# A change to a kernel

A Trainium2 kernel in raw Bass. Each change is traced through the code before it is run; then its result is given, and at the end why.

## The inputs

From the reference program:

~~~python
kernel_name = 'mk_gnn_resnorm_d4_gnn_r32_1c2ccd'
~~~

The reference program's inputs, by name, type and shape:

~~~text
x: float32 [50000, 64]
src: int32 [50000]
dst: int32 [50000]
edge_type_8: int32 [50000]
edge_weight1: float32 [50000, 1]
L1_gnn_W: float32 [8, 64, 64]
L2_gnn_eW1: float32 [129, 128]
L2_gnn_eb1: float32 [128]
L2_gnn_eW2: float32 [128, 128]
L2_gnn_eb2: float32 [128]
L2_gnn_nW1: float32 [192, 128]
L2_gnn_nb1: float32 [128]
L2_gnn_nW2: float32 [128, 64]
L2_gnn_nb2: float32 [64]
L3_gnn_W1: float32 [64, 64]
L3_gnn_b1: float32 [64]
L3_gnn_W2: float32 [64, 64]
L3_gnn_b2: float32 [64]
L3_gnn_W_emb: float32 [64, 64]
L3_gnn_b_emb: float32 [64]
~~~

## The kernel

This version passes the check below. Parts that the changes do not touch are left out, as marked.

~~~python
import numpy as np
import concourse.bass as bass
from concourse import mybir
from contextlib import ExitStack
F32 = mybir.dt.float32
F16 = mybir.dt.float16
I32 = mybir.dt.int32
ALU = mybir.AluOpType
ACT = mybir.ActivationFunctionType
AX = mybir.AxisListType
P = 128
N = 50000
D = 64
HID = 128
REL = 8
QUAD = 4
QUADS = 98
ROUNDS = QUADS // 2
QE = QUAD * P
FULLQ = N // QE
RESTQ = N - FULLQ * QE
T = QUADS * QUAD
NR = P * T
PADKEY = NR - 1
NA = NR + P
CH = 28
CHUNKS = T // CH
CROUNDS = CHUNKS // 2
CW = CH * D
# ... lines 30 to 35 stand in the diff
def flip128(nc, out, a, ident):
    return nc.tensor.matmul(out, a, ident, is_transpose=True, start=True, stop=True)
def clear(nc, sems):
    with nc.Block() as block:
# ... lines 40 to 43 left out
def rounds(eng, count, body):
    body(0, True, False)
    with eng.Fori(1, count - 1) as i:
        body(i, False, False)
    body(count - 1, False, True)
def chunk_of(table, c):
    return table[0:NR, :].rearrange("(p t) f -> p (t f)", p=P)[:, bass.ds(c * CW, CW)]
# ... lines 51 to 55 left out
def edge_pass(nc, label, K, sources, key, sums, width, kind, zero=(), weights=None, degrees=False):
    ng = len(sources)
    nt = len(sums)
    with ExitStack() as ctx:
        def sb(name, shape, dt=F32):
            return ctx.enter_context(nc.sbuf_tensor(f"{label}_{name}", shape, dt))
        def ps(name, shape):
            return ctx.enter_context(nc.psum_tensor(f"{label}_{name}", shape, F32))
        sems = []
        def sem(name):
            sems.append(K["semaphore"](f"edge_{name}"))
            return sems[-1]
        def own_sem(name):
            return K["semaphore"](f"{label}_{name}")
        gidx = [[sb(f"gidx{g}_{h}", [P, QUAD], I32) for h in range(2)] for g in range(ng)]
        rows = [sb(f"rows{h}", [P, QUAD, D * ng]) for h in range(2)]
# ... lines 72 to 83 left out
        s_rows = [own_sem(f"rows{h}") for h in range(2)]
# ... lines 85 to 92 left out
        s_zero = sem("zero")
        s_turn = sem("turn")
        if kind == "rel":
            s_mask = sem("mask")
            s_z = sem("z")
# ... lines 98 to 104 stand in the diff
            s_ew = [sem(f"ew{h}") for h in range(2)]
            s_pt = sem("pt")
            s_ht = sem("ht")
            s_p1 = sem("p1")
            s_e1 = sem("e1")
# ... lines 110 to 113 left out
            e1 = sb("e1", [P, QE])
# ... lines 115 to 120 left out
        if degrees:
            s_hot = sem("hot")
            s_deg = sem("deg")
            s_root = sem("root")
            hot_high = [sb(f"hot_high{h}", [P, QUAD, P], F16) for h in range(2)]
            hot_low = [sb(f"hot_low{h}", [P, QUAD, T], F16) for h in range(2)]
# ... lines 127 to 133 left out
        def _(sp):
            def clear_piece(i):
                for table in zero:
                    flat = table.rearrange("(p t) f -> p (t f)", p=P)
                    piece = flat.shape[1] // (ROUNDS - 1)
                    sp.dma_start(flat[:, bass.ds(i * piece, piece)], K["zero"][:, 0:piece]).then_inc(s_zero, 16)
            def load_weights(q, h, part):
                sp.dma_start(ew[h][0:1, 0:part],
                             weights["ew"][bass.ds(q * QE, part)].rearrange("(a n) -> a n", a=1)
                             ).then_inc(s_ew[h], 16)
            def body(i, first, last):
                for h in range(2):
                    q = i * 2 + h
                    if kind == "mlp":
                        if not first:
                            sp.wait_ge(s_p1, q - 1)
                        load_weights(q, h, RESTQ if last and h == 1 else QE)
                    if zero and h == 1 and not last:
                        if not first:
                            sp.wait_ge(s_sum, q - 2)
                        clear_piece(i)
            if zero or kind == "mlp":
                rounds(sp, ROUNDS, body)
            if zero:
                sp.wait_ge(s_zero, 16 * len(zero) * (ROUNDS - 1))
        @block.gpsimd
        def _(pool):
# ... lines 161 to 166 left out
            def scatter_tile(q, h, j, first):
# ... lines 168 to 171 left out
                pool.sem_inc(s_turn, 1)
# ... lines 173 to 181 left out
            def body(i, first, last):
                for h in range(2):
# ... lines 184 to 188 left out
                    if not last:
                        pool.wait_ge(s_gidx, q + 3)
                        if kind == "rel":
                            pool.wait_ge(s_z, 4 * q + 4)
                        elif kind == "mlp":
                            pool.wait_ge(s_pt, q + 1)
                        else:
                            pool.wait_ge(s_sum, q + 1)
                        if not scatters:
                            pool.sem_inc(s_turn, 1)
# ... lines 199 to 212 left out
        def _(dve):
# ... lines 214 to 217 left out
            def hand_over(q, h, fresh):
# ... lines 219 to 222 left out
                if kind == "mlp":
# ... lines 224 to 228 left out
            def body(i, first, last):
                for h in range(2):
# ... lines 231 to 240 left out
                    nc.vector.tensor_tensor(same[h][:, :, :], p_key[h][:, :, :],
                                            bc(keys[h][:, :].unsqueeze(2), [P, QUAD, P]),
                                            ALU.is_equal).then_inc(s_same, 1)
                    dve.wait_ge(s_same, q + 1)
                    for j in range(QUAD):
                        if j:
                            dve.wait_ge(s_cnt, q * 7 + j)
                        nc.vector.tensor_tensor_reduce(
                            out=scratch[:, :], in0=same[h][:, j, :], in1=K["before"][:, :], scale=1.0,
                            scalar=0.0, op0=ALU.mult, op1=ALU.add, accum_out=earlier[:, j:j + 1]
                        ).then_inc(s_cnt, 1)
                    nc.vector.tensor_scalar(away[:, :], keys[h][:, :], -1.0, K["spare"][:, 0:1],
                                            ALU.mult, ALU.add).then_inc(s_cnt, 1)
                    dve.wait_ge(s_cnt, q * 7 + 5)
                    nc.vector.scalar_tensor_tensor(out=step[:, :], in0=earlier[:, :], scalar=0.5,
                                                   in1=away[:, :], op0=ALU.is_gt, op1=ALU.mult
                                                   ).then_inc(s_cnt, 1)
                    dve.wait_ge(s_cnt, q * 7 + 6)
                    nc.vector.tensor_tensor(target[h][:, :], step[:, :], keys[h][:, :], ALU.add
# ... lines 260 to 262 left out
                        stage_gather(q + 2, h)
                    if degrees:
                        if not first:
                            dve.wait_ge(s_deg, q - 1)
# ... lines 267 to 283 stand in the diff
                    if kind == "mlp":
                        dve.wait_ge(s_p2, q + 1)
                        if not (first and h == 0):
                            dve.wait_ge(s_e2, q)
                        nc.vector.tensor_tensor(biased[:, :, :], p_2[:, :, :],
                                                bc(weights["b2"][:, :].unsqueeze(1), [P, QUAD, HID]),
                                                ALU.add).then_inc(s_b2, 1)
                    if not (first and h == 0):
                        hand_over(q - 1, 1 - h, first)
            rounds(dve, ROUNDS, body)
            hand_over(QUADS - 1, 1, False)
            if degrees:
                dve.wait_ge(s_deg, QUADS)
                nc.vector.tensor_scalar(K["dinv"][:, :], p_deg[:, 0:T], 1.0, None, ALU.add).then_inc(s_root, 1)
# ... lines 298 to 300 left out
        def _(pe):
            def spread(h):
                for j in range(QUAD):
                    last = nc.tensor.matmul(p_key[h][:, j, :], bc(keys[h][:, j:j + 1], [P, P]),
                                            K["ident"][:, :], start=True, stop=True)
# ... lines 306 to 308 left out
            def body(i, first, last):
                for h in range(2):
# ... lines 311 to 317 left out
                    if kind == "mlp":
                        if not (first and h == 0):
                            pe.wait_ge(s_ht, q)
                        for j in range(QUAD):
                            last_mm = flip128(nc, p_t[:, j * P:(j + 1) * P], rows[h][:, j, :],
                                                          K["ident"][:, :])
                        last_mm.then_inc(s_pt, 1)
# ... lines 325 to 328 left out
                        nc.tensor.matmul(p_1[:, :], weights["W1"][:, :], ht[:, :], start=True, stop=False)
                        nc.tensor.matmul(p_1[:, :], weights["w1d"][:, :], ew[h][:, :], start=False,
# ... lines 331 to 334 left out
                        for j in range(QUAD):
                            last_mm = nc.tensor.matmul(p_2[:, j, :], e1[:, j * P:(j + 1) * P],
                                                       weights["W2"][:, :], start=True, stop=True)
# ... lines 338 to 342 left out
                    if kind == "rel":
                        def finish(j):
                            pe.wait_ge(s_ztb, 4 * q + j + 1)
                            for c in range(4):
                                mm = nc.tensor.matmul(p_sum[h][:, j, 0:D], ztb[j % 2][:, c, :],
                                                      weights["W"][:, c, :], start=c == 0, stop=c == 3)
                            return mm
                        for j in range(QUAD):
                            pe.wait_ge(s_z, 4 * q + j + 1)
                            if not (first and h == 0 and j < 2):
                                pe.wait_ge(s_ztb, 4 * q + j - 1)
# ... lines 354 to 360 stand in the diff
                                finish(j - 1)
                        finish(QUAD - 1).then_inc(s_sum, 1)
                    else:
                        if degrees:
                            pe.wait_ge(s_hot, q + 1)
                            for j in range(QUAD):
                                mm = nc.tensor.matmul(p_deg[:, 0:T], hot_high[h][:, j, :], hot_low[h][:, j, :],
# ... lines 368 to 370 left out
                        message = e2 if kind == "mlp" else rows[h]
# ... lines 372 to 375 left out
            rounds(pe, ROUNDS, body)
        @block.scalar
        def _(act):
            def hand_over(q, h, fresh):
# ... lines 380 to 382 left out
                nc.scalar.copy(total[h][:, :, :], p_sum[h][:, :, 0:width]).then_inc(s_total, 1)
            def body(i, first, last):
                for h in range(2):
                    q = i * 2 + h
                    if kind == "rel":
                        for j in range(QUAD):
                            act.wait_ge(s_zt, 4 * q + j + 1)
                            nc.scalar.copy(ztb[j % 2][:, :, :], p_zt[j % 2][:, :, :]).then_inc(s_ztb, 1)
                    if kind == "mlp":
                        act.wait_ge(s_pt, q + 1)
                        if not (first and h == 0):
                            act.wait_ge(s_p1, q)
                        nc.scalar.copy(ht[:, :], p_t[:, :]).then_inc(s_ht, 1)
# ... lines 396 to 398 left out
                        nc.scalar.activation(e1[:, :], p_1[:, :], ACT.Silu,
                                             bias=weights["b1"][:, 0:1]).then_inc(s_e1, 1)
# ... lines 401 to 404 left out
                    if kind != "mlp" and not (first and h == 0):
                        hand_over(q - 1, 1 - h, first)
            rounds(act, ROUNDS, body)
            if kind != "mlp":
                hand_over(QUADS - 1, 1, False)
            if degrees:
                act.wait_ge(s_root, 1)
# ... lines 412 to 418 stand in the diff
        sems = []
        def sem(name):
            sems.append(ctx.enter_context(nc.semaphore(f"pre_{name}")))
            return sems[-1]
        lists = (("src", src, PADKEY), ("dst", dst, PADKEY), ("rel", rel, 0))
# ... lines 424 to 427 left out
        highi = sb("highi", [P, QUAD, QUADS], I32)
        below = sb("below", [P, QUAD, QUADS])
        iotai = sb("iotai", [P, T], I32)
        iota16 = K["iota16"]
# ... lines 432 to 444 stand in the diff
        s_inc = sem("inc")
        s_const = sem("const")
        s_rawf = sem("rawf")
        s_pt = sem("pt")
        s_v = sem("v")
# ... lines 450 to 452 left out
        s_root = sem("root")
# ... lines 454 to 456 left out
        def _(pool):
            nc.gpsimd.memset(K["ident"][:, :], 0.0).then_inc(s_const, 1)
            nc.gpsimd.memset(K["before"][:, :], 1.0).then_inc(s_const, 1)
            pool.wait_ge(s_const, 2)
            nc.gpsimd.affine_select(out=K["ident"][:, :], in_=K["ident"][:, :],
                                    compare_op=ALU.not_equal, fill=1.0, base=0, pattern=[[-1, P]],
                                    channel_multiplier=1).then_inc(s_const, 1)
            nc.gpsimd.affine_select(out=K["before"][:, :], in_=K["before"][:, :],
                                    compare_op=ALU.is_gt, fill=0.0, base=0, pattern=[[-1, P]],
                                    channel_multiplier=1).then_inc(s_const, 1)
            nc.gpsimd.iota(iotai[:, :], [[1, T]], base=0, channel_multiplier=0).then_inc(s_const, 1)
# ... lines 468 to 493 stand in the diff
            for n in range(3):
                nc.vector.tensor_copy(rawf[n][:, :], raw[n][:, :]).then_inc(s_rawf, 1)
            dve.wait_ge(s_const, 6)
# ... lines 497 to 508 stand in the diff
                nc.vector.tensor_copy(K[name][:, :, :], p_t[n][:, :, 0:QUADS]).then_inc(s_v, 1)
                v += 1
                if n < 2:
                    nc.vector.tensor_copy(K[name + "i"][:, :, :], p_t[n][:, :, 0:QUADS]).then_inc(s_v, 1)
                    v += 1
                    dve.wait_ge(s_v, v)
                    nc.vector.tensor_scalar(highi[:, :, :], K[name][:, :, :], 1.0 / T, 0.5 / T,
                                            ALU.mult, ALU.add).then_inc(s_v, 1)
                    dve.wait_ge(s_v, v + 1)
                    nc.vector.tensor_copy(high[n][:, :, :], highi[:, :, :]).then_inc(s_v, 1)
                    dve.wait_ge(s_v, v + 2)
                    nc.vector.scalar_tensor_tensor(out=low[n][:, :, :], in0=high[n][:, :, :],
                                                   scalar=float(-T), in1=K[name][:, :, :],
                                                   op0=ALU.mult, op1=ALU.add).then_inc(s_v, 1)
                    dve.wait_ge(s_v, v + 3)
                    nc.vector.tensor_scalar(below[:, :, :], low[n][:, :, :], 0.0, None, ALU.is_lt
                                            ).then_inc(s_v, 1)
                    dve.wait_ge(s_v, v + 4)
                    nc.vector.tensor_tensor(high[n][:, :, :], high[n][:, :, :], below[:, :, :],
                                            ALU.subtract).then_inc(s_v, 1)
                    nc.vector.scalar_tensor_tensor(out=low[n][:, :, :], in0=below[:, :, :],
                                                   scalar=float(T), in1=low[n][:, :, :],
                                                   op0=ALU.mult, op1=ALU.add).then_inc(s_v, 1)
                    v += 6
            dve.wait_ge(s_v, v)
            def body(i, first, last):
                for h in range(2):
# ... lines 536 to 538 left out
                    one_hot(nc, K, high[0], low[0], bass.ds(q, 1), hot_high[h], hot_low[h]).then_inc(s_hot, 1)
            rounds(dve, ROUNDS, body)
            dve.wait_ge(s_deg, QUADS)
            nc.vector.tensor_scalar(present[:, :], p_deg[:, 0:T], 0.5, None, ALU.is_gt).then_inc(s_v, 1)
            nc.vector.tensor_scalar(K["dis"][:, :], p_deg[:, 0:T], 1.0, None, ALU.max).then_inc(s_max, 1)
# ... lines 544 to 550 stand in the diff
            for n in range(3):
                pe.wait_ge(s_rawf, n + 1)
                for j in range(QUAD):
                    mm = flip128(nc, p_t[n][:, j, 0:QUADS], rawf[n][:, j * P:(j + 1) * P],
                                             K["ident"][0:QUADS, 0:QUADS])
                mm.then_inc(s_pt, 1)
            def body(i, first, last):
                for h in range(2):
                    q = i * 2 + h
                    pe.wait_ge(s_hot, q + 1)
                    for j in range(QUAD):
                        mm = nc.tensor.matmul(p_deg[:, 0:T], hot_high[h][:, j, :], hot_low[h][:, j, :],
# ... lines 563 to 565 left out
            rounds(pe, ROUNDS, body)
        @block.scalar
        def _(act):
            for to, of in K["loads"]:
                act.dma_start(to, of).then_inc(s_weights, 16)
            act.wait_ge(s_max, 1)
# ... lines 572 to 581 stand in the diff
    with ExitStack() as ctx:
        def sb(name, shape, dt=F32):
            return ctx.enter_context(nc.sbuf_tensor(f"{label}_{name}", shape, dt))
        def ps(name, shape):
            return ctx.enter_context(nc.psum_tensor(f"{label}_{name}", shape, F32))
        sems = []
        def sem(name):
            sems.append(K["semaphore"](f"node_{name}"))
            return sems[-1]
        widths = [t.shape[1] for t in ins]
        got = [[sb(f"in{n}_{h}", [P, CH, w]) for h in range(2)] for n, w in enumerate(widths)]
# ... lines 593 to 598 stand in the diff
        s_done = sem("done")
        s_v = sem("v")
        s_w = sem("w")
        s_value = sem("value")
# ... lines 603 to 606 left out
        s_x3 = sem("x3")
        cent = sb("cent", [P, CH, D])
        sq = sb("sq", [P, CH, D])
        mean = sb("mean", [P, CH])
        var = sb("var", [P, CH])
        std = sb("std", [P, CH])
        rstd = sb("rstd", [P, CH])
        if dense:
            s_ones = sem("ones")
            s_z = sem("z")
            s_pt = sem("pt")
# ... lines 618 to 622 left out
            z = [sb(f"z{h}", [P, CH, D]) for h in range(2)] if conv else None
            flat_a = [sb(f"flat_a{n}", [P, QE]) for n in range(NQ)] if wide else None
            flat_x = [sb(f"flat_x{n}", [D + 1, QE]) for n in range(NQ)]
            p_a = [ps(f"p_a{b}", [P, QE]) for b in range(2)] if wide else None
            p_x = [ps(f"p_x{b}", [P, QE]) for b in range(2)]
            p_o = [ps(f"p_o{b}", [P, QUAD, P]) for b in range(2)]
            if kind == "mlp":
                u = [sb(f"u{b}", [P, QE]) for b in range(2)]
# ... lines 631 to 647 stand in the diff
                    of = result[n][h][:, :, :].rearrange("p t f -> p (t f)")
                    if kind != "conv2":
                        sp.dma_start(chunk_of(table, c), of).then_inc(s_out[h], 16)
                        continue
                    full, tail = table
                    to = full[0:LASTP * T, :].rearrange("(p t) f -> p (t f)", p=LASTP)
                    sp.dma_start(to[0:112, bass.ds(c * CW, CW)], of[0:112, :]).then_inc(s_out[h], 16)
# ... lines 655 to 677 stand in the diff
                             tail[0:LASTT, :].rearrange("(a n) f -> a (n f)", a=8)).then_inc(s_tail, 16)
                sp.wait_ge(s_tail, 16)
        @block.vector
        def _(dve):
            def scale_of(name, c):
                return bc(K[name][:, bass.ds(c * CH, CH)].unsqueeze(2), [P, CH, D])
            def before(i, k, first):
                c = i * 2 + k
                h = k % 2
# ... lines 687 to 693 stand in the diff
                    dve.wait_ge(s_v, 2 * c + 1)
                    nc.vector.tensor_tensor(v, v, scale_of("dis", c), ALU.mult).then_inc(s_v, 1)
# ... lines 696 to 718 stand in the diff
                if dense:
                    dve.wait_ge(s_o, (c + 1) * NQ)
                else:
                    dve.wait_ge(s_value, c + 1)
                nc.vector.tensor_reduce(mean[:, :], value[h][:, :, :], AX.X, ALU.add).then_inc(s_w, 1)
                dve.wait_ge(s_w, 3 * c + 1)
                nc.vector.tensor_scalar(mean[:, :], mean[:, :], 1.0 / D, None, ALU.mult).then_inc(s_w, 1)
                dve.wait_ge(s_w, 3 * c + 2)
                nc.vector.tensor_tensor(cent[:, :, :], value[h][:, :, :],
                                        bc(mean[:, :].unsqueeze(2), [P, CH, D]), ALU.subtract).then_inc(s_c, 1)
            def norm(i, h, first):
                c = i * 2 + h
                dve.wait_ge(s_sq, c + 1)
                nc.vector.tensor_reduce(var[:, :], sq[:, :, :], AX.X, ALU.add).then_inc(s_var, 1)
# ... lines 733 to 735 left out
                if not first:
                    dve.wait_ge(s_out[h], 16 * stores * i)
                op = nc.vector.tensor_tensor(result[0][h][:, :, :], cent[:, :, :],
                                             bc(rstd[:, :].unsqueeze(2), [P, CH, D]), ALU.mult)
                if kind == "mlp":
                    op.then_inc(s_x3, 1)
                    dve.wait_ge(s_x3, c + 1)
                    op = nc.vector.tensor_tensor(result[1][h][:, :, :], result[0][h][:, :, :],
                                                 scale_of("dinv", c), ALU.mult)
                op.then_inc(s_done, 1)
            if dense:
                for n in range(NQ):
                    op = nc.vector.memset(flat_x[n][D:D + 1, :], 1.0)
                op.then_inc(s_ones, 1)
# ... lines 750 to 760 stand in the diff
                        center(i, h)
                        if not dense and not (last and h == 1):
                            before(i, h + 1, first)
                        norm(i, h, first)
                    else:
                        dve.wait_ge(s_o, (c + 1) * NQ)
                        if not first:
# ... lines 768 to 775 stand in the diff
            def square(c):
                act.wait_ge(s_c, c + 1)
                nc.scalar.activation(sq[:, :, :], cent[:, :, :], ACT.Square).then_inc(s_sq, 1)
            def root(c):
                act.wait_ge(s_var, c + 1)
                nc.scalar.activation(std[:, :], var[:, :], ACT.Sqrt, scale=1.0 / D,
                                     bias=K["eps"][:, 0:1]).then_inc(s_std, 1)
            def to_sbuf(i, k, first):
                m, c, h, b, n = place(i, k)
                act.wait_ge(s_pt, m + 1)
                if not (first and k < NQ):
                    act.wait_ge(s_q, m + 1 - NQ)
                if wide:
                    w = D if kind == "conv2" else P
                    nc.scalar.copy(flat_a[n][0:w, :], p_a[b][0:w, :])
                nc.scalar.copy(flat_x[n][0:D, :], p_x[b][0:D, :]).then_inc(s_t, 1)
            def out_of(i, k, first):
                m, c, h, b, n = place(i, k)
                act.wait_ge(s_q, m + 1)
                if n == 0 and not (first and k < NS):
                    act.wait_ge(s_c if normed else s_done, c - 1)
                nc.scalar.activation(value[h][:, n * QUAD:(n + 1) * QUAD, :], p_o[b][:, :, 0:D],
                                     ACT.Relu if kind == "conv1" else ACT.Copy).then_inc(s_o, 1)
            def body(i, first, last):
                if not dense:
                    for h in range(2):
                        square(i * 2 + h)
                        root(i * 2 + h)
                    return
                for k in range(NS):
                    m, c, h, b, n = place(i, k)
                    if not (last and k == NS - 1):
                        to_sbuf(i, k + 1, first)
                    if kind == "mlp":
# ... lines 810 to 812 left out
                        nc.scalar.activation(u[b][:, :], p_1[b][:, :], ACT.Silu,
                                             bias=weights["b1"][:, 0:1]).then_inc(s_u, 1)
                    if not (first and k == 0):
                        out_of(i, k - 1, first)
                    if normed and not (first and h == 0):
                        if n == 3:
# ... lines 819 to 833 stand in the diff
                return
# ... lines 835 to 841 stand in the diff
                    pe.wait_ge(s_t, m - 1)
                pe.sem_inc(s_turn, 1)
                x_of = {"mlp": got[0], "conv1": z, "conv2": got[-1]}[kind]
                a_of = {"mlp": got[-1], "conv1": None, "conv2": z}[kind]
                for j in range(QUAD):
                    t = n * QUAD + j
                    if wide:
                        w = D if kind == "conv2" else P
                        flip128(nc, p_a[b][0:w, j * P:(j + 1) * P], a_of[h][:, t, :], K["ident"][:, :])
                    mm = flip128(nc, p_x[b][0:D, j * P:(j + 1) * P], x_of[h][:, t, :], K["ident"][:, :])
                mm.then_inc(s_pt, 1)
            def first_product(i, k, first):
# ... lines 854 to 857 left out
                nc.tensor.matmul(p_1[b][:, :], weights["Wa"][:, :], flat_a[n][:, :], start=True, stop=False)
                nc.tensor.matmul(p_1[b][:, :], weights["Wx"][:, :], flat_x[n][0:D, :], start=False,
                                 stop=True).then_inc(s_p, 1)
            def second_product(i, k, first):
                m, c, h, b, n = place(i, k)
                pe.wait_ge(s_t, m + 1)
                if kind == "mlp":
# ... lines 865 to 867 left out
                for j in range(QUAD):
                    part = slice(j * P, (j + 1) * P)
                    mm = nc.tensor.matmul(p_o[b][:, j, 0:D], flat_x[n][0:D + 1, part],
                                          weights["res"][0:D + 1, :], start=True, stop=not wide)
                    if kind == "mlp":
                        mm = nc.tensor.matmul(p_o[b][:, j, 0:D], u[b][:, part], weights["W2"][:, :],
                                              start=False, stop=True)
                    elif kind == "conv2":
                        mm = nc.tensor.matmul(p_o[b][:, j, 0:D], flat_a[n][0:D, part], weights["W2"][0:D, :],
                                              start=False, stop=True)
                mm.then_inc(s_q, 1)
            def body(i, first, last):
                for k in range(NS):
                    if not (last and k == NS - 1):
                        flip(i, k + 1, first)
                    if kind == "mlp":
# ... lines 884 to 890 left out
            rounds(pe, CROUNDS, body)
            if kind == "mlp":
# ... lines 893 to 895 left out
def gnn(nc, x, src, dst, rel, ew, W, eW1, eb1, eW2, eb2, nW1, nb1, nW2, nb2, W1, b1, W2, b2, We, be, out):
    def table(name, rows=NR, width=D):
        return nc.dram_tensor(name, [rows, width], F32, kind="Internal").ap()
    xp = table("x_padded")
    y0 = table("y0")
    x1 = table("x1")
    x2 = table("x2")
    x3 = table("x3")
    y3 = table("y3")
    y4 = table("y4")
    tail = table("out_tail", T)
    sums0 = [table(f"sums0_{n}", NA) for n in range(2)]
    sums1 = [table(f"sums1_{n}", NA) for n in range(2)]
    sums2 = [table("sums2", NA, HID)]
    sums3 = [table(f"sums3_{n}", NA) for n in range(2)]
    sums4 = [table(f"sums4_{n}", NA) for n in range(2)]
    with ExitStack() as ctx:
        def sb(name, shape, dt=F32):
            return ctx.enter_context(nc.sbuf_tensor(name, shape, dt))
        K = {name: sb(name, shape) for name, shape in (
            ("ident", [P, P]), ("before", [P, P]), ("iota", [P, T]), ("spare", [P, 1]), ("eps", [P, 1]),
            ("src", [P, QUAD, QUADS]), ("dst", [P, QUAD, QUADS]),
            ("rel", [P, QUAD, QUADS]), ("dis", [P, T]), ("dinv", [P, T]), ("zero", [P, PIECE]))}
# ... lines 919 to 924 left out
        K["iota16"] = sb("iota16", [P, T], F16)
        K["high_dst"] = sb("high_dst", [P, QUAD, QUADS])
        K["low_dst"] = sb("low_dst", [P, QUAD, QUADS])
        K["srci"] = sb("srci", [P, QUAD, QUADS], I32)
        K["dsti"] = sb("dsti", [P, QUAD, QUADS], I32)
        wrel = sb("wrel", [P, 4, D])
# ... lines 931 to 939 left out
        w1b = sb("w1b", [D + 1, D])
        w2 = sb("w2", [D, D])
        resn = sb("resn", [D + 1, D])
        rese = sb("rese", [D + 1, D])
        inc = sb("inc", [D + 1, D])
        K["residuals"] = (resn, rese, inc)
# ... lines 946 to 949 left out
        loads = ((wrel[:, :, :], W.rearrange("(c r) i h -> (r i) c h", r=2)), (we1[:, :], eW1[0:2 * D, :]),
                 (we1d[:, :], eW1[2 * D:2 * D + 1, :]), (we2[:, :], eW2), (be1[:, :], column(eb1)),
                 (be2[:, :], eb2.partition_broadcast(P)), (wnx[:, :], nW1[0:D, :]), (wna[:, :], nW1[D:D + HID, :]),
                 (wn2[:, :], nW2), (bn1[:, :], column(nb1)), (w1b[0:D, :], W1), (w1b[D:D + 1, :], row(b1)),
# ... lines 954 to 976 stand in the diff
def kernel(**inputs):
    import numpy as _np
    import concourse.bacc as _bacc
# ... lines 980 to 989 left out
    args.append(nc.dram_tensor("out_x", (N, D), F32, kind="ExternalOutput").ap())
# ... lines 991 to 993 left out
~~~

## The check

Each version is built for the chip and then run in the instruction-level simulator with its race detector on. The run must end, and the outputs must be finite and agree with the reference within bounds. A version can fail by a data race, a semaphore race, a deadlock, NaN or inf, wrong values, a read of memory that it has not written, or a refusal by the build. The simulator fills memory that was never written with NaN and refuses most reads of bytes that still belong to an earlier tile. The race detector takes semaphore waits and drains, with what follows from them, as order. Queue order serves between TensorE's matmuls and transposes, except in the row-tile case below; on another engine it does not order a compute instruction's write after an earlier compute instruction's read, whatever the distance. It also counts as data races, when nothing orders them, two engines on one PSUM bank and 32-partition quadrant, reads included; two matmuls from different row tiles of one tiling mode into one bank and quadrant; and two Pool instructions in which different Q7 cores both read or both write the same 16 partitions, the cores being counted from each operand's start partition. A wait on an engine's compute instruction covers its earlier compute instructions. Most reads of SBUF or PSUM bytes last written under another tensor's name are refused, padding included.

## Change 1, to the kernel above

~~~diff
--- before.py
+++ after.py
@@ -30,6 +30,9 @@
 LASTP = P - 1
 LASTT = N - LASTP * T
 EPS = 1e-5
+XPARTS = 8
+XC = T // XPARTS
+XW = XC * D
 PIECE = NA * D // P // 8
 def bc(ap, shape):
     return ap.to_broadcast(shape)
@@ -98,7 +101,7 @@
             s_zt = sem("zt")
             s_ztb = sem("ztb")
             mask = [sb(f"mask{h}", [P, QUAD, REL]) for h in range(2)]
-            z = [sb(f"z{h}", [P, REL, D]) for h in range(2)]
+            z = [sb(f"z{j}", [P, REL, D]) for j in range(QUAD)]
             ztb = [sb(f"ztb{h}", [P, QUAD, P]) for h in range(2)]
             p_zt = [ps(f"p_zt{h}", [P, QUAD, P]) for h in range(2)]
         if kind == "mlp":
@@ -267,17 +270,15 @@
                         one_hot(nc, K, K["high_dst"], K["low_dst"], bass.ds(q, 1), hot_high[h], hot_low[h]
                                 ).then_inc(s_hot, 1)
                     if kind == "rel":
-                        if not first:
-                            dve.wait_ge(s_zt, 4 * q - 4)
                         nc.vector.tensor_tensor(mask[h][:, :, :],
                                                 bc(K["iota"][:, 0:REL].unsqueeze(1), [P, QUAD, REL]),
                                                 bc(K["rel"][:, :, q].unsqueeze(2), [P, QUAD, REL]),
                                                 ALU.is_equal).then_inc(s_mask, 1)
                         dve.wait_ge(s_mask, q + 1)
                         for j in range(QUAD):
-                            if not (first and h == 0 and j < 2):
-                                dve.wait_ge(s_zt, 4 * q + j - 1)
-                            nc.vector.tensor_tensor(z[j % 2][:, :, :],
+                            if not (first and h == 0):
+                                dve.wait_ge(s_zt, 4 * q + j - 3)
+                            nc.vector.tensor_tensor(z[j][:, :, :],
                                                     bc(rows[h][:, j, :].unsqueeze(1), [P, REL, D]),
                                                     bc(mask[h][:, j, :].unsqueeze(2), [P, REL, D]),
                                                     ALU.mult).then_inc(s_z, 1)
@@ -354,7 +355,7 @@
                             for c in range(4):
                                 mm = nc.tensor.matmul(
                                     p_zt[j % 2][:, c, :],
-                                    z[j % 2][:, 2 * c:2 * c + 2, :].rearrange("p r f -> p (r f)"),
+                                    z[j][:, 2 * c:2 * c + 2, :].rearrange("p r f -> p (r f)"),
                                     same[h][:, j, :], start=True, stop=True)
                             mm.then_inc(s_zt, 1)
                             if j:
@@ -412,7 +413,7 @@
                 nc.scalar.activation(K["dinv"][:, :], K["dinv"][:, :], ACT.Sqrt).then_inc(s_root, 1)
         inner.close()
         clear(nc, sems)
-def prepare(nc, K, src, dst, rel, x, xp, sums):
+def prepare(nc, K, src, dst, rel, x, xp, y0, sums):
     with ExitStack() as ctx:
         def sb(name, shape, dt=F32):
             return ctx.enter_context(nc.sbuf_tensor(f"pre_{name}", shape, dt))
@@ -432,13 +433,16 @@
         sparei = sb("sparei", [P, 1], I32)
         hot_high = [sb(f"hot_high{h}", [P, QUAD, P], F16) for h in range(2)]
         hot_low = [sb(f"hot_low{h}", [P, QUAD, T], F16) for h in range(2)]
-        root = sb("root", [P, T])
+        xall = sb("xall", [P, T, D])
         present = sb("present", [P, T])
         p_t = [ctx.enter_context(nc.psum_tensor(f"pre_p_t{k}", [P, QUAD, P], F32)) for k in range(3)]
         p_deg = ctx.enter_context(nc.psum_tensor("pre_p_deg", [P, 512], F32))
         s_padded = sem("padded")
         s_raw = sem("raw")
         s_x = sem("x")
+        s_xp = sem("xp")
+        s_y = sem("y")
+        s_y0 = sem("y0")
         s_zero = sem("zero")
         s_clear = sem("clear")
         s_weights = sem("weights")
@@ -468,26 +472,37 @@
             nc.gpsimd.iota(sparei[:, :], [[1, 1]], base=NR, channel_multiplier=1).then_inc(s_const, 1)
         @block.sync
         def _(sp):
-            sp.wait_ge(s_padded, 3)
+            sp.wait_ge(s_padded, 4)
             for n, (_, a, _) in enumerate(lists):
                 sp.dma_start(raw[n][0:96, :], a[0:96 * QE].rearrange("(q e) -> q e", e=QE)).then_inc(s_raw, 16)
                 sp.dma_start(raw[n][96:97, :], a[96 * QE:97 * QE].rearrange("(q e) -> q e", e=QE)).then_inc(s_raw, 16)
                 sp.dma_start(raw[n][97:98, 0:RESTQ], a[97 * QE:N].rearrange("(q e) -> q e", q=1)).then_inc(s_raw, 16)
-            sp.dma_start(xp[0:N, :].rearrange("(a n) f -> a (n f)", a=16),
-                         x.rearrange("(a n) f -> a (n f)", a=16)).then_inc(s_x, 16)
-            sp.wait_ge(s_zero, 1)
-            sp.dma_start(xp[N:NR, :].rearrange("(a n) f -> a (n f)", a=16),
-                         K["zero"][0:16, 0:(NR - N) // 16 * D]).then_inc(s_x, 16)
+            full = x[0:LASTP * T, :].rearrange("(p t) f -> p (t f)", p=LASTP)
+            rows = xall[:, :, :].rearrange("p t f -> p (t f)")
+            for a in range(0, T * D, XW):
+                for p0, p1 in ((0, 112), (112, LASTP)):
+                    sp.dma_start(rows[p0:p1, a:a + XW], full[p0:p1, a:a + XW]).then_inc(s_x, 16)
+            sp.dma_start(rows[LASTP:P, 0:LASTT * D],
+                         x[LASTP * T:N, :].rearrange("(a n) f -> a (n f)", a=1)).then_inc(s_x, 16)
+            sp.wait_ge(s_x, 16 * (2 * XPARTS + 1))
+            to = xp.rearrange("(p t) f -> p (t f)", p=P)
+            for n in range(XPARTS):
+                sp.dma_start(to[:, n * XW:(n + 1) * XW], rows[:, n * XW:(n + 1) * XW]).then_inc(s_xp, 16)
             for table in sums:
                 flat = table.rearrange("(p t) f -> p (t f)", p=P)
                 for a in range(0, flat.shape[1], PIECE):
                     sp.dma_start(flat[:, a:a + PIECE], K["zero"][:, :]).then_inc(s_clear, 16)
-            sp.wait_ge(s_x, 32)
+            to = y0.rearrange("(p t) f -> p (t f)", p=P)
+            for n in range(XPARTS):
+                sp.wait_ge(s_y, n + 1)
+                sp.dma_start(to[:, n * XW:(n + 1) * XW], rows[:, n * XW:(n + 1) * XW]).then_inc(s_y0, 16)
+            sp.wait_ge(s_y0, 16 * XPARTS)
             sp.wait_ge(s_clear, 16 * len(sums) * (NA * D // P // PIECE))
         @block.vector
         def _(dve):
             for n, (_, _, pad) in enumerate(lists):
                 nc.vector.memset(raw[n][:, :], pad).then_inc(s_padded, 1)
+            nc.vector.memset(xall[96:P, LASTT:T, :], 0.0).then_inc(s_padded, 1)
             nc.vector.memset(K["zero"][:, :], 0.0).then_inc(s_zero, 1)
             nc.vector.memset(K["eps"][:, :], EPS)
             dve.wait_ge(s_raw, 16 * 9)
@@ -497,12 +512,6 @@
             nc.vector.tensor_copy(K["iota"][:, :], iotai[:, :])
             nc.vector.tensor_copy(iota16[:, :], iotai[:, :])
             nc.vector.tensor_copy(K["spare"][:, :], sparei[:, :])
-            resn, rese, inc = K["residuals"]
-            nc.vector.tensor_copy(resn[0:D, :], K["ident"][0:D, 0:D])
-            nc.vector.tensor_copy(inc[0:D, :], K["ident"][0:D, 0:D]).then_inc(s_inc, 1)
-            dve.wait_ge(s_inc, 1)
-            dve.wait_ge(s_weights, 16 * len(K["loads"]))
-            nc.vector.tensor_tensor(rese[:, :], rese[:, :], inc[:, :], ALU.add)
             v = 0
             for n, name in enumerate(("src", "dst", "rel")):
                 dve.wait_ge(s_pt, n + 1)
@@ -544,7 +553,19 @@
             dve.wait_ge(s_root, 1)
             nc.vector.reciprocal(K["dis"][:, :], K["dis"][:, :]).then_inc(s_v, 1)
             dve.wait_ge(s_v, v + 2)
-            nc.vector.tensor_tensor(K["dis"][:, :], K["dis"][:, :], present[:, :], ALU.mult)
+            nc.vector.tensor_tensor(K["dis"][:, :], K["dis"][:, :], present[:, :], ALU.mult).then_inc(s_v, 1)
+            dve.wait_ge(s_v, v + 3)
+            dve.wait_ge(s_xp, 16 * XPARTS)
+            for n in range(XPARTS):
+                part = xall[:, n * XC:(n + 1) * XC, :]
+                nc.vector.tensor_tensor(part, part, bc(K["dis"][:, n * XC:(n + 1) * XC].unsqueeze(2), [P, XC, D]),
+                                        ALU.mult).then_inc(s_y, 1)
+            resn, rese, inc = K["residuals"]
+            nc.vector.tensor_copy(resn[0:D, :], K["ident"][0:D, 0:D])
+            nc.vector.tensor_copy(inc[0:D, :], K["ident"][0:D, 0:D]).then_inc(s_inc, 1)
+            dve.wait_ge(s_inc, 1)
+            dve.wait_ge(s_weights, 16 * len(K["loads"]))
+            nc.vector.tensor_tensor(rese[:, :], rese[:, :], inc[:, :], ALU.add)
         @block.tensor
         def _(pe):
             pe.wait_ge(s_const, 6)
@@ -572,10 +593,10 @@
             nc.scalar.activation(K["dis"][:, :], K["dis"][:, :], ACT.Sqrt).then_inc(s_root, 1)
         inner.close()
         clear(nc, sems)
-def node_pass(nc, label, K, kind, ins, outs, weights=None):
+def node_pass(nc, label, K, kind, ins, outs, weights=None, copy=None):
     dense = kind in ("mlp", "conv1", "conv2")
     conv = kind in ("conv1", "conv2")
-    normed = kind not in ("scale", "conv1")
+    normed = kind != "conv1"
     wide = kind in ("mlp", "conv2")
     NQ = CH // QUAD
     NS = 2 * NQ
@@ -593,6 +614,7 @@
         result = [[sb(f"out{n}_{h}", [P, CH, D]) for h in range(2)] for n in range(len(outs))]
         value = [sb(f"value{h}", [P, CH, D]) for h in range(2)]
         s_in = [sem(f"in{h}") for h in range(2)]
+        s_late = [sem(f"late{h}") for h in range(2)]
         s_out = [sem(f"out{h}") for h in range(2)]
         s_turn = sem("turn")
         s_tail = sem("tail")
@@ -631,17 +653,19 @@
                 p_1 = [ps(f"p_1{b}", [P, QE]) for b in range(2)]
         inner = ctx.enter_context(ExitStack())
         block = inner.enter_context(nc.Block())
-        stores = 3 if kind == "conv2" else len(outs)
+        stores = 3 if kind == "conv2" else len(outs) + (copy is not None)
+        late = 1 if kind == "conv2" else 0
+        early = len(ins) - late
         def place(i, k):
             return i * NS + k, i * 2 + k // NQ, (k // NQ) % 2, k % 2, k % NQ
         @block.sync
         def _(sp):
-            def load(c, h):
-                for n, table in enumerate(ins):
+            def load(c, h, of, signal):
+                for n in of:
                     w = widths[n]
                     sp.dma_start(got[n][h][:, :, :].rearrange("p t f -> p (t f)"),
-                                 table[0:NR, :].rearrange("(p t) f -> p (t f)", p=P)[:, bass.ds(c * (CH * w), CH * w)]
-                                 ).then_inc(s_in[h], 16)
+                                 ins[n][0:NR, :].rearrange("(p t) f -> p (t f)", p=P)[:, bass.ds(c * (CH * w), CH * w)]
+                                 ).then_inc(signal[h], 16)
             def store(c, h):
                 sp.wait_ge(s_done, c + 1)
                 for n, table in enumerate(outs):
@@ -655,23 +679,36 @@
                     sp.dma_start(to[112:LASTP, bass.ds(c * CW, CW)], of[112:LASTP, :]).then_inc(s_out[h], 16)
                     sp.dma_start(tail.rearrange("(a t) f -> a (t f)", a=1)[:, bass.ds(c * CW, CW)],
                                  of[LASTP:P, :]).then_inc(s_out[h], 16)
-            load(0, 0)
+                if copy is not None:
+                    sp.dma_start(chunk_of(copy, c), of).then_inc(s_out[h], 16)
+            load(0, 0, range(early), s_in)
+            load(0, 0, range(early, len(ins)), s_late)
+            if copy is not None:
+                sp.dma_start(copy[NR:NA, :], K["zero"][:, 0:D]).then_inc(s_tail, 16)
             def body(i, first, last):
                 for h in range(2):
                     c = i * 2 + h
                     if not (last and h == 1):
                         if not (first and h == 0):
-                            if dense:
+                            if kind == "mlp":
                                 sp.wait_ge(s_pt, c * NQ)
+                            elif conv:
+                                sp.wait_ge(s_z, c)
                             else:
                                 sp.wait_ge(s_value, c)
-                        load(c + 1, 1 - h)
+                        load(c + 1, 1 - h, range(early), s_in)
+                        if late:
+                            if not (first and h == 0):
+                                sp.wait_ge(s_pt, c * NQ)
+                            load(c + 1, 1 - h, range(early, len(ins)), s_late)
                     if not (first and h == 0):
                         store(c - 1, 1 - h)
             rounds(sp, CROUNDS, body)
             store(CHUNKS - 1, 1)
             for h in range(2):
                 sp.wait_ge(s_out[h], 16 * stores * CROUNDS)
+            if copy is not None:
+                sp.wait_ge(s_tail, 16)
             if kind == "conv2":
                 full, tail = outs[0]
                 sp.dma_start(full[LASTP * T:N, :].rearrange("(a n) f -> a (n f)", a=8),
@@ -687,7 +724,7 @@
                 g = [got[n][h][:, :, :] for n in range(len(ins))]
                 if kind == "mlp":
                     return
-                dve.wait_ge(s_in[h], 16 * len(ins) * (i + k // 2 + 1))
+                dve.wait_ge(s_in[h], 16 * early * (i + k // 2 + 1))
                 if kind == "norm0":
                     v = value[h][:, :, :]
                     nc.vector.tensor_tensor(v, g[1], g[2], ALU.add).then_inc(s_v, 1)
@@ -696,23 +733,13 @@
                     dve.wait_ge(s_v, 2 * c + 2)
                     nc.vector.tensor_tensor(v, v, g[0], ALU.add).then_inc(s_value, 1)
                 elif kind == "norm":
-                    v = value[h][:, :, :]
-                    nc.vector.tensor_tensor(v, g[1], g[2], ALU.add).then_inc(s_v, 1)
-                    dve.wait_ge(s_v, c + 1)
-                    nc.vector.tensor_tensor(v, v, g[0], ALU.add).then_inc(s_value, 1)
-                elif kind == "scale":
-                    if not (first and k < 2):
-                        dve.wait_ge(s_out[h], 16 * stores * i)
-                    nc.vector.tensor_tensor(result[0][h][:, :, :], g[0], scale_of("dis", c), ALU.mult
-                                            ).then_inc(s_value, 1)
+                    nc.vector.tensor_tensor(value[h][:, :, :], g[0], g[1], ALU.add).then_inc(s_value, 1)
                 else:
                     if not (first and k < 2):
                         dve.wait_ge(s_pt, (c - 1) * NQ)
                     v = z[h][:, :, :]
                     nc.vector.tensor_tensor(v, g[0], g[1], ALU.add).then_inc(s_v, 1)
-                    dve.wait_ge(s_v, 2 * c + 1)
-                    nc.vector.tensor_tensor(v, v, g[2], ALU.add).then_inc(s_v, 1)
-                    dve.wait_ge(s_v, 2 * c + 2)
+                    dve.wait_ge(s_v, c + 1)
                     nc.vector.tensor_tensor(v, v, scale_of("dinv", c), ALU.mult).then_inc(s_z, 1)
             def center(i, h):
                 c = i * 2 + h
@@ -750,11 +777,6 @@
             def body(i, first, last):
                 for h in range(2):
                     c = i * 2 + h
-                    if kind == "scale":
-                        before(i, h, first)
-                        dve.wait_ge(s_value, c + 1)
-                        dve.sem_inc(s_done, 1)
-                        continue
                     if conv and not (last and h == 1):
                         before(i, h + 1, first)
                     if normed:
@@ -768,8 +790,7 @@
                             dve.wait_ge(s_out[h], 16 * stores * i)
                         nc.vector.tensor_tensor(result[0][h][:, :, :], value[h][:, :, :],
                                                 scale_of("dinv", c), ALU.mult).then_inc(s_done, 1)
-            if kind != "scale":
-                before(0, 0, True)
+            before(0, 0, True)
             rounds(dve, CROUNDS, body)
         @block.scalar
         def _(act):
@@ -819,15 +840,14 @@
                             square(c - 1)
                         if n == 5:
                             root(c - 1)
-            if kind != "scale":
-                if dense:
-                    to_sbuf(0, 0, True)
-                rounds(act, CROUNDS, body)
-                if dense:
-                    out_of(CROUNDS - 1, NS - 1, False)
-                    if normed:
-                        square(CHUNKS - 1)
-                        root(CHUNKS - 1)
+            if dense:
+                to_sbuf(0, 0, True)
+            rounds(act, CROUNDS, body)
+            if dense:
+                out_of(CROUNDS - 1, NS - 1, False)
+                if normed:
+                    square(CHUNKS - 1)
+                    root(CHUNKS - 1)
         @block.tensor
         def _(pe):
             if not dense:
@@ -835,7 +855,10 @@
             def flip(i, k, first):
                 m, c, h, b, n = place(i, k)
                 if n == 0:
-                    pe.wait_ge(s_in[h], 16 * len(ins) * (i + k // NS + 1))
+                    if kind == "mlp":
+                        pe.wait_ge(s_in[h], 16 * early * (i + k // NS + 1))
+                    if late:
+                        pe.wait_ge(s_late[h], 16 * late * (i + k // NS + 1))
                     if conv:
                         pe.wait_ge(s_z, c + 1)
                 if not (first and k < 2):
@@ -954,23 +977,20 @@
                  (w2[:, :], W2), (resn[D:D + 1, :], row(nb2)), (rese[0:D, :], We), (rese[D:D + 1, :], row(b2)),
                  (inc[D:D + 1, :], row(be)))
         K["loads"] = loads
-        prepare(nc, K, src, dst, rel, x, xp, sums0)
-        node_pass(nc, "n0", K, "scale", [xp], [y0])
-        edge_pass(nc, "e0", K, [(y0, K["dsti"])], K["src"], sums0, D, "plain", zero=sums1,
-                  degrees=True)
-        node_pass(nc, "n1", K, "norm0", [xp] + sums0, [x1])
-        edge_pass(nc, "e1", K, [(x1, K["srci"])], K["dst"], sums1, D, "rel", zero=sums2,
-                  weights={"W": wrel})
-        node_pass(nc, "n2", K, "norm", [x1] + sums1, [x2])
+        prepare(nc, K, src, dst, rel, x, xp, y0, sums0)
+        edge_pass(nc, "e0", K, [(y0, K["dsti"])], K["src"], sums0, D, "plain", zero=sums1[1:], degrees=True)
+        node_pass(nc, "n1", K, "norm0", [xp] + sums0, [x1], copy=sums1[0])
+        edge_pass(nc, "e1", K, [(x1, K["srci"])], K["dst"], sums1, D, "rel", zero=sums2, weights={"W": wrel})
+        node_pass(nc, "n2", K, "norm", sums1, [x2])
         edge_pass(nc, "e2", K, [(x2, K["srci"]), (x2, K["dsti"])], K["src"], sums2, HID, "mlp",
-                  zero=sums3,
+                  zero=sums3[1:],
                   weights={"W1": we1, "w1d": we1d, "W2": we2, "b1": be1, "b2": be2, "ew": ew})
-        node_pass(nc, "n3", K, "mlp", [x2] + sums2, [x3, y3],
+        node_pass(nc, "n3", K, "mlp", [x2] + sums2, [x3, y3], copy=sums3[0],
                   weights={"Wx": wnx, "Wa": wna, "W2": wn2, "b1": bn1, "res": resn})
-        edge_pass(nc, "e3", K, [(y3, K["srci"])], K["dst"], sums3, D, "plain", zero=sums4)
-        node_pass(nc, "n4", K, "conv1", sums3 + [y3], [y4], weights={"res": w1b})
+        edge_pass(nc, "e3", K, [(y3, K["srci"])], K["dst"], sums3, D, "plain", zero=sums4[1:])
+        node_pass(nc, "n4", K, "conv1", sums3, [y4], copy=sums4[0], weights={"res": w1b})
         edge_pass(nc, "e4", K, [(y4, K["srci"])], K["dst"], sums4, D, "plain")
-        node_pass(nc, "n5", K, "conv2", sums4 + [y4, x3], [(out, tail)], weights={"W2": w2, "res": rese})
+        node_pass(nc, "n5", K, "conv2", sums4 + [x3], [(out, tail)], weights={"W2": w2, "res": rese})
 _INS = ["x", "src", "dst", "edge_type_8", "edge_weight1", "L1_gnn_W", "L2_gnn_eW1", "L2_gnn_eb1",
         "L2_gnn_eW2", "L2_gnn_eb2", "L2_gnn_nW1", "L2_gnn_nb1", "L2_gnn_nW2", "L2_gnn_nb2",
         "L3_gnn_W1", "L3_gnn_b1", "L3_gnn_W2", "L3_gnn_b2", "L3_gnn_W_emb", "L3_gnn_b_emb"]
~~~

### Trace

1. The diff, hunk by hunk.
 - Constants XPARTS=8, XC=49, XW=3136.
 - Edge pass "rel": z goes from two buffers to four, the `s_zt` waits change, the mask wait goes, and TensorE reads z[j].
 - `prepare`: takes y0; drops `root`, adds `xall` [128,392,64] and semaphores `s_xp`, `s_y`, `s_y0`.
 - `prepare`, SP: x goes through `xall` to xp and y0; the old `s_zero` wait and the padding store go.
 - `prepare`, DVE: one more memset, the residual block moved to the end, and eight scaled products added.
 - `node_pass`: kind "scale" removed, `s_late` and `copy` added, load waits split, norm and conv sums shortened.
 - `gnn`: some sums tables are now seeded by `copy` instead of zeros.

2. z buffers. The product for (q, j) waits `s_zt` at 4q+j-3. TensorE's increment for (q-1, j) is number 4(q-1)+j+1 = 4q+j-3. At q=1, j=0 that is 1; at q=97, j=3 it is 388, which is tile 387 and belongs to q=96, j=3. Each z[j] is therefore free when it is rewritten. Growth is 4 KiB, small.

3. mask. With the wait on 4q-4 gone, is mask[h] overwritten while products of q-2 still read it? The last product of q-1 waited `s_zt` at 4(q-1)+3-3 = 4q-4, which is the last tile of q-2; TensorE had waited `s_z` for that tile. DVE's earlier reads are therefore behind a wait, and the suspicion closes.

4. `xall` space and shape. It takes 392·64·4 = 100352 bytes per partition. The visible neighbours (K's tables with zero at 12576 bytes, raw, hot) are some tens of KiB, so the sum is well short of the Trainium skill's figure of about 208 KiB usable. The memset covers partitions 96 to 127 from t=216, a legal quadrant start.

5. `xall` load. SP waits `s_padded` at 4: three raw memsets and the `xall` memset. The loads over partitions 96 to 126 are thus ordered after the zero fill. Counting `s_x`: 8 column pieces × 2 partition ranges = 16, plus one tail of 216 rows, gives 17 DMAs, 272, and the wait is `16 * (2 * XPARTS + 1)` = 272. Every DMA must have landed. Partition 127 has rows 0 to 215 from x and the rest zero, so all of xp is defined.

6. `xall` scaling in place. DVE waits `s_v` at v+3: present, reciprocal, product make three. It then waits `s_xp` at 128, all eight xp stores. SP waits `s_y` at n+1 before each y0 store. Reads and writes of `xall` are ordered on both sides.

7. The clearing loop that follows the xp stores: `sp.dma_start(flat[:, a:a + PIECE], K["zero"][:, :]).then_inc(s_clear, 16)`. Who writes K["zero"], and what orders that before these reads? The writer is `nc.vector.memset(K["zero"][:, :], 0.0).then_inc(s_zero, 1)` on DVE. Before the change `sp.wait_ge(s_zero, 1)` stood on SP ahead of the loop. That line is removed together with the padding store, and no other wait on `s_zero` appears in the SP block, which the hunk prints in full up to the end.

8. Does another wait imply it? SP's waits before the loop are `s_padded` at 4 and `s_x` at 272. The fourth `s_padded` increment belongs to the `xall` memset, which DVE issues immediately before the K["zero"] memset. A wait covers earlier instructions of that engine, not the next one. The `s_x` increments come from DMAs that SP itself issued after `s_padded`, and DVE takes no part in them. The first later SP wait on DVE is `s_y`, after all the clears have been issued. So no path runs from the memset to the DMA reads.

9. Does time help? The clears come after about 13 MB of traffic in and the xp stores being issued, so the memset has very likely finished and the bytes would be zero. The check, however, takes only semaphore waits and drains, with what follows from them, as order between a DMA's read and another engine's write. The Trainium skill's overview likewise says the engines run in parallel and synchronise only through semaphores. The memset write and the DMA read of K["zero"] stay unordered on every schedule.

10. `node_pass` loads. For conv, the early load of chunk c+1 waits `s_z` at c, so chunk c-1's sum has read the same half. The late load of x3 waits `s_pt` at 7c, so the flips of chunk c-1 are done. `late` is 1 only for conv2; flip waits `s_late[h]` at 16 per round. In "mlp", early is 2 and the flip waits 32 per round. Conv now increments `s_v` once per chunk and waits c+1. These agree.

11. `copy`. After the loop over outs, `of` is the last result: x1 in n1, y3 in n3, y4 in n4, which are the seeds the dropped addends need. `stores` counts it, so results are not rewritten early. Rows NR to NA get zeros with `s_tail` at 16. The edge pass zeroes only `sums[1:]`, so no table is left unseeded. By n1 the K["zero"] memset is behind the block end of `prepare`.

12. Residual block. K["ident"] is behind `s_const` at 6, and the added rows are behind `s_weights`; the first reader is in a later pass. Closed.

13. Weighing. Buffers, counts and seeds hold everywhere else. The one fault is the lost wait on `s_zero`: the DMA reads of K["zero"] in `prepare` have no order after DVE's memset. It is met in the first block, before any value is compared, and depends on no schedule. The forecast is a data race reported on K["zero"].

Verdict before the run: it fails with a data race (chance of passing: 4 in 100).

### Result

The version failed with a data race.

~~~text
RaceCondition: Single-core race (core 0)
READ(zero) without proper synchronization with prior op WRITE(zero) which is DVE instruction #5, but this READ is only synchronized with DVE instructions through #4. The current op is SDMA packets on HWDGE queue of SP (qSPDynamicHW) engines 0,1,2,3,4,5,6,7,8,9,10,11,12,13,14,15 (#34 on engine 0).
Prior Instruction I-139 : DVE Memset out=[dt.float32@zero_set:[[3144, 128], [1, 3144]]] mode=Const constant=0  update:S[pre_zero]++1
Current Instruction I-99 :  SP DMACopy out=[dt.float32@sums0_0_set:[[25152, 128], [1, 3144]]] in=[dt.float32@zero_set:[[3144, 128], [1, 3144]]] queue=qSPDynamicHW mode=Copy oob_is_err=True cce_op=AluOpType.bypass single_packet=False ant_dge_precooked=True  update:S[pre_clear]+=16
~~~

## Trying a fix

Steps 7 and 8 found this fault. DVE instruction #5 is the memset of K["zero"], the one increment of pre_zero; the read is synchronized only through #4, the xall memset counted by `s_padded`. SP needs its dropped `s_zero` wait back before the clearing loop.

~~~diff
--- before.py
+++ after.py
@@ -489,4 +489,5 @@
             for n in range(XPARTS):
                 sp.dma_start(to[:, n * XW:(n + 1) * XW], rows[:, n * XW:(n + 1) * XW]).then_inc(s_xp, 16)
+            sp.wait_ge(s_zero, 1)
             for table in sums:
                 flat = table.rearrange("(p t) f -> p (t f)", p=P)
~~~

The restored wait puts every clearing DMA after the only memset that increments `s_zero`. DVE reaches that memset without waiting for anything, so no deadlock arises. The xp stores need only `s_x` and stay ahead of the wait. The remaining risk is a second fault that the first hid, in the moved x path, the four z buffers or the split load waits; the counts recounted there agree. Chance of passing: 84 in 100.

The patched version passed the check.

The run confirms that the added wait closes the race and that no second fault shows in this check; the patched version was not run on a chip. It cures the fault: each clearing DMA now follows the write it reads. Only the chance to issue clears ahead of that memset is given up, and the xp stores stay before the wait. No printed place needs the same mending, since the later reads of K["zero"] lie behind the end of `prepare`'s block.

## Why change 1 failed

The rule that decides the case is the check's: only semaphore waits and drains, with what follows from them, order a DMA's read after another engine's write. Before the change, the `sp.wait_ge(s_zero, 1)` in front of the padding store also protected the clearing loop behind it on SP.

On a chip the order is missing too, since the Trainium skill's overview says engines synchronise only through semaphores. Yet the clears follow about 12.8 MB of loads (some 30 µs at the page's rates), against about 3.3 µs for 3144 elements at one per cycle. Wrong zeros look unlikely; not run.

The trace in hindsight. The forecast before the first run was right. Steps 7 and 8 decided it and hold.

Step 11 is false in "The edge pass zeroes only `sums[1:]`". The call for e1 passes `zero=sums2`, a whole one-table list; only e0, e2 and e3 pass a `[1:]` slice. Its finding that no table is left unseeded stands, since `prepare` clears both sums0 tables.

Step 4 rested on a space sum that left-out lines keep from being formed; the simulator run shows that the version was built. The patched version differs from the failing one by the single wait, so the doubts closed in steps 2, 3, 5, 6, 10 and 12 hold for the check.

To carry over. When a wait is removed, alone or together with the instruction behind it, list the later reads and writes on that queue that relied on it, and check whether another wait or drain, with what follows from it, reaches the access that each must follow. Here the remaining wait stopped one memset short of it.
